# A change to a kernel

A Trainium2 kernel in raw Bass. Each change is traced through the code before it is run; then its result is given, and at the end why.

## The inputs

From the reference program:

~~~python
kernel_name = 'mk_seq_preln_d1_jaxref_r4_0067f9'
~~~

The reference program's inputs, by name, type and shape:

~~~text
L0_attn_x: float32 [2, 2048, 256]
L0_attn_in_proj_w: float32 [1024, 256]
L0_attn_conv_w: float32 [512, 1, 4]
L0_attn_conv_b: float32 [512]
L0_attn_x_proj_w: float32 [33, 512]
L0_attn_A_log: float32 [16]
L0_attn_D: float32 [512]
L0_attn_out_proj_w: float32 [256, 512]
L0_ffn_W_exp: float32 [256, 1024]
L0_ffn_b_exp: float32 [1024]
L0_ffn_up_weights: float32 [10, 512, 2, 2]
L0_ffn_up_bias: float32 [1024]
L0_ffn_down_weights: float32 [10, 512, 2, 2]
L0_ffn_W_con: float32 [1024, 256]
L0_ffn_b_con: float32 [256]
L0_ffn_down_bias: float32 [256]
~~~

## The kernel

This version passes the check below. Parts that the changes do not touch are left out, as marked.

~~~python
from contextlib import ExitStack
import concourse.bass as bass
from concourse import mybir
F32 = mybir.dt.float32
F32R = mybir.dt.float32r
PARTS = ("high", "low")
PASSES = ((0, 0), (0, 1), (1, 0))
ALU = mybir.AluOpType
ACT = mybir.ActivationFunctionType
AXIS_X = mybir.AxisListType.X
P = 128
BATCH = 2
LENGTH = 2048
DM = 256
DI = 512
NS = 16
TAPS = 4
HID = 1024
TILE = 512
TILES = LENGTH // TILE
GR = TILE // P
MB = DM // P
CB = DI // P
HB = HID // P
BL = 16
NB = P // BL
HALO = TAPS - 1
XD = 1 + 2 * NS
SLOT = 32
LOW = 7
# ... lines 31 to 38 stand in the diff
    + [("up", j, 1) for j in range(HB)]
)
SMALL_ORDER = (
    [("ln1T", m, b) for b in range(BATCH) for m in range(MB)]
# ... lines 43 to 45 left out
    + [("ln2T", m, 0) for m in range(MB)]
    + [("ct", 0, 1), ("cbd", 0, 1), ("u", 0, 1), ("cb", 0, 1), ("cb", 1, 1), ("moff", 0, 1)]
    + [("ln2T", m, 1) for m in range(MB)]
)
# ... lines 50 to 56 stand in the diff
    def value(self, k, b, n, ago=0):
        return k * self.total + (b - ago) * self.count + n
class Banks:
    def __init__(self, nc, ctx, name, tiles, order):
        self.tiles, self.order = tiles, order
        self.written = [ctx.enter_context(nc.semaphore(f"{name}{i}_written")) for i in range(len(tiles))]
        self.read = [ctx.enter_context(nc.semaphore(f"{name}{i}_read")) for i in range(len(tiles))]
        self.place, self.products, self.takes = {}, [0] * len(tiles), [0] * len(tiles)
        for n, use in enumerate(order):
            bank = n % len(tiles)
            before = self.takes[bank]
            self.products[bank] += 1
            self.takes[bank] += TAKES.get(use[0], 1)
            self.place[use] = (bank, self.products[bank], before, self.takes[bank])
    def bank(self, use):
        return self.place[use][0]
    def value(self, k, use, ago, of):
        name, i, b = use
        place = self.place[(name, i, (b - ago) % BATCH)]
        total = (self.products if of == "written" else self.takes)[place[0]]
        n = place[{"written": 1, "free": 2, "read": 3}[of]]
        return place[0], (k + (b - ago) // BATCH) * total + n
# ... lines 79 to 81 left out
):
    ctx = ExitStack()
    with ctx:
        def sb(name, shape, dt=F32):
            return ctx.enter_context(nc.sbuf_tensor(name, shape, dt))
        def sem(name):
            return ctx.enter_context(nc.semaphore(name))
        with ExitStack() as under:
            low_w, paths, (wexpT, mixed) = (
                [under.enter_context(nc.sbuf_tensor(f"{name}{i}", shape, F32)) for i in range(2)]
# ... lines 92 to 95 left out
        w_in = [sb(f"w_in_{part}", [P, MB, 2 * DI], F32R) for part in PARTS]
# ... lines 97 to 100 left out
        taps = sb("taps", [P, CB, TAPS])
        tap_bias = sb("tap_bias", [P, CB])
# ... lines 103 to 105 left out
        after = sb("after", [P, P])
# ... lines 107 to 113 left out
        ones = sb("ones", [P, P])
        minus_half = sb("minus_half", [P, GR])
        rate_before = sb("rate_before", [P, NB, NS])
# ... lines 117 to 124 stand in the diff
        state = [sb(f"state{b}", [P, DI]) for b in range(BATCH)]
        state_end = [sb(f"state_end{b}", [NS, DI]) for b in range(BATCH)]
        xdT = sb("xdT", [P, TILE])
# ... lines 128 to 159 left out
        exp_of_one = sb("exp_of_one", [P, 1])
# ... lines 161 to 170 left out
        def tile_of(name, i, b):
            return where[name].tiles[where[name].bank((name, i, b))]
        def written(eng, k, name, i, b, ago=0):
            bank, value = where[name].value(k, (name, i, b), ago, "written")
            eng.wait_ge(where[name].written[bank], value)
        def read(eng, k, name, i, b, ago=0, takes=None):
            bank, value = where[name].value(k, (name, i, b), ago, "read" if takes is None else "free")
            eng.wait_ge(where[name].read[bank], value + (takes or 0))
        def free(eng, k, name, i, b):
            bank, value = where[name].value(k, (name, i, b), 0, "free")
            eng.wait_ge(where[name].read[bank], value)
        def mark_written(ins, name, i, b):
            ins.then_inc(where[name].written[where[name].bank((name, i, b))], 1)
        def mark_read(ins, name, i, b):
            ins.then_inc(where[name].read[where[name].bank((name, i, b))], 1)
        x_loaded = [sem(f"x_loaded{b}") for b in range(BATCH)]
        out_stored = Signal(sem("out_stored"), 16)
        var1 = Signal(sem("var1"), 1)
        rstd1 = Signal(sem("rstd1"), 1)
        norm1 = Signal(sem("norm1"), GR)
# ... lines 191 to 200 stand in the diff
        exp_ready = Signal(sem("exp_ready"), 1)
        dB_ready = Signal(sem("dB_ready"), 1)
        delta_ready = Signal(sem("delta_ready"), 1)
        gap_w_ready = Signal(sem("gap_w_ready"), 1)
        c_placed = Signal(sem("c_placed"), 1)
        bd_ready = Signal(sem("bd_ready"), 1)
        sums_ready = Signal(sem("sums_ready"), 1)
        decays_ready = Signal(sem("decays_ready"), 1)
        group_decay_ready = Signal(sem("group_decay_ready"), 1)
        gaps_ready = Signal(sem("gaps_ready"), 1)
        diag_gaps = Signal(sem("diag_gaps"), 1)
        diag_exp = Signal(sem("diag_exp"), 1)
# ... lines 213 to 218 left out
        first_state = Signal(sem("first_state"), 1)
        states_ready = Signal(sem("states_ready"), 1)
        gated = Signal(sem("gated"), CB)
        x1b_ready = Signal(sem("x1b_ready"), 1)
        hid_high = Signal(sem("hid_high"), HB)
# ... lines 224 to 233 stand in the diff
                eng.sem_inc(s.handle, s.total)
        in_loaded = [sem(f"in_loaded{h}") for h in range(2)]
# ... lines 236 to 245 left out
        made = sem("made")
        taken = [sem(f"taken{i}") for i in range(2)]
        highs = sem("highs")
# ... lines 249 to 295 left out
        def wait_taken(eng, product):
            n = number[product]
            eng.wait_ge(taken[n % 2], n // 2 + 1)
# ... lines 299 to 312 left out
        def wait_mixed(eng, i, n, *blocks):
            eng.wait_ge(mixed_up[i], n * HB + max(blocks) + 1)
# ... lines 315 to 327 left out
        def _(sp):
            def load_first(b):
                sp.dma_start(x_in[b][:, :, :], x[b, 0:TILE, :].rearrange("(c p) d -> p c d", p=P)).then_inc(x_loaded[b], 16)
            load_first(0)
            sp.dma_start(taps[:, :, :], conv_w.rearrange("(g p) o k -> p g (o k)", p=P)).then_inc(conv_loaded, 16)
            sp.dma_start(tap_bias[:, :], conv_b.rearrange("(g p) -> p g", p=P), allow_slow_non_contiguous=True).then_inc(conv_loaded, 16)
# ... lines 334 to 369 left out
        def _(pool):
            start(pool, by_pool)
            count = [0]
            def select(out_ap, in_ap, op, base, cm, pattern):
                pool.affine_select(out=out_ap, in_=in_ap, compare_op=op, fill=0.0, base=base, pattern=pattern,
                                   channel_multiplier=cm).then_inc(mask_steps, 1)
                count[0] += 1
                pool.wait_ge(mask_steps, count[0])
            pool.memset(ident[:, :], 0.0).then_inc(mask_steps, 1)
            pool.memset(minus_half[:, :], -0.5).then_inc(mask_steps, 1)
            count[0] = 2
# ... lines 381 to 388 stand in the diff
                pool.tensor_tensor(rstd[:, slot, :], var_eps[:, slot, :], minus_half[:, :], ALU.pow)\
                    .then_inc(ready.handle, 1)
            rstd_of(1, 0, 0, var1, rstd1)
            pool.wait_ge(masks_made, 1)
            for s in range(LOW):
                rows = 2**(s + 1)
                ins = pool.tensor_copy(perm[0:rows, s, :].rearrange("q (r w) -> q r w", w=rows),
                                       ident[0:rows, 0:rows].unsqueeze(1).to_broadcast([rows, P // rows, rows]))
            ins.then_inc(perm_made, 1)
            pool.memset(ones[:, :], 1.0).then_inc(mask_steps, 1)
            pool.memset(restart[:, :, :], 1.0).then_inc(mask_steps, 1)
            count[0] += 2
            pool.wait_ge(mask_steps, count[0])
# ... lines 402 to 414 left out
            for b in range(BATCH):
                pool.memset(state[b][:, :], 0.0)
                ins = pool.memset(state_end[b][:, :], 0.0)
            ins.then_inc(zeroed, 1)
            steps_done = [0]
            def multiply_paths(i, stages):
                for s in stages:
# ... lines 422 to 427 left out
                    ins = pool.tensor_tensor(wide_as, wide_as,
                                             spread[i][:, at:at + cols].unsqueeze(2).to_broadcast([P, cols, 2**s]), ALU.mult)
                    if s < LOW - 1:
                        steps_done[0] += 1
                        ins.then_inc(path_steps, 1)
                        pool.wait_ge(path_steps, steps_done[0])
                    else:
                        ins.then_inc(paths_ready, 1)
# ... lines 436 to 445 left out
            def place_c(k, b):
                read(pool, k, "xdtok", 0, b)
                written(pool, k, "cb", 1, b, ago=1)
                pool.tensor_tensor(c_place[:, :, :, :],
                                   xd[:, :, 1 + NS:XD].unsqueeze(3).to_broadcast([P, GR, NS, BL]),
                                   row_in_block[:, :].unsqueeze(1).unsqueeze(1).to_broadcast([P, GR, NS, BL]),
                                   ALU.mult).then_inc(c_placed.handle, 1)
            def mask_b(k, b):
                pool.wait_ge(dB_ready.handle, dB_ready.value(k, b, 1))
                written(pool, k, "bd", 0, b, ago=1)
                pool.tensor_tensor(bd_tok[:, :, :, :],
                                   dB[:, :, :].unsqueeze(2).to_broadcast([P, GR, NB, NS]),
                                   before_block[:, :].unsqueeze(1).unsqueeze(3).to_broadcast([P, GR, NB, NS]),
                                   ALU.mult).then_inc(bd_ready.handle, 1)
            def diagonal_gaps(k, b):
                pool.wait_ge(gaps_ready.handle, gaps_ready.value(k, b, 1))
                pool.wait_ge(diag_summed.handle, diag_summed.value(k, b, 1, ago=1))
                pool.tensor_tensor(diag[:, :, :, :],
                                   gaps[:, :, :].unsqueeze(2).to_broadcast([P, GR, NS, BL]),
                                   rates[:, :].unsqueeze(1).unsqueeze(3).to_broadcast([P, GR, NS, BL]),
                                   ALU.mult).then_inc(diag_gaps.handle, 1)
            def weigh_gaps(k, b):
                pool.wait_ge(dB_ready.handle, dB_ready.value(k, b, 1))
# ... lines 469 to 473 left out
            def place_c_block(k, b):
                pool.wait_ge(c_block_ready.handle, c_block_ready.value(k, b, 1))
                written(pool, k, "cbd", 0, b, ago=1)
                pool.tensor_tensor(cbd_tok[:, :, :, :], c_block[:, :, :].unsqueeze(2).to_broadcast([P, GR, NB, NS]),
                                   in_block[:, :].rearrange("p (j u) -> p j u", u=BL)[:, :, 0:1].unsqueeze(1)
                                   .to_broadcast([P, GR, NB, NS]), ALU.mult).then_inc(cbd_ready.handle, 1)
            def diagonal_times_b(k, b):
                pool.wait_ge(diag_exp.handle, diag_exp.value(k, b, 1))
# ... lines 482 to 484 left out
            def residual_with_bias(k, b):
                read(pool, k, "out", 1, b)
                pool.wait_ge(out_stored.handle, out_stored.value(k, b, 16, ago=1))
                pool.tensor_tensor(x1b, x1[:, :, :], bias_out[:, :].unsqueeze(1).to_broadcast([P, GR, DM]),
                                   ALU.add).then_inc(x1b_ready.handle, 1)
# ... lines 490 to 522 left out
        def _(pe):
            def make(product):
# ... lines 525 to 573 left out
                elif name == "w_up":
# ... lines 575 to 581 left out
                        last = pe.matmul(bank[:, g * DM:(g + 1) * DM], paths[DOWN][:, (2 * i + g) * P:(2 * i + g + 1) * P],
                                         con_mixed[:, 2 * i + g, :], start=True, stop=True)
                last.then_inc(made, 1)
            def prepare(step):
                for product in steps[step]:
                    make(product)
                if step == 3:
                    for m in range(MB):
                        wait_taken(pe, ("w_in", m, 1))
                elif step == 4:
                    wait_taken(pe, ("w_x", 0, 0))
                elif step == 8:
                    pe.wait_ge(masks_made, 2)
                    pe.wait_ge(zeroed, 2)
                elif step == 14:
                    for h in range(2):
                        wait_taken(pe, ("w_out", h, 0))
                elif step == 16:
                    for q in range(4):
                        wait_taken(pe, ("w_down", q, 0))
            for banks in (WIDE, SMALL, ACC):
                for handle, total in zip(banks.written, banks.products):
                    pe.sem_inc(handle, total)
            start(pe, [down_steps])
            pe.wait_ge(masks_made, 1)
            def transposes(k, name, b, source, ready):
                for m in range(MB):
                    bank = tile_of(name, m, b)
# ... lines 610 to 612 left out
                            pe.wait_ge(ready.handle, ready.value(k, b, c + 1))
                        last = pe.transpose(bank[:, c * P:(c + 1) * P], source[:, c, m * P:(m + 1) * P], ident[:, :])
                    mark_written(last, name, m, b)
# ... lines 616 to 622 stand in the diff
                    last = pe.matmul(bank[:, :], w_in[w][:, m, e * P:(e + 1) * P], xnT[x][:, m, :],
                                     start=n == 0, stop=n == MB * len(PASSES) - 1)
                mark_written(last, "in", e, b)
            def x_projection(k, b):
                bank = tile_of("xp", 0, b)
                free(pe, k, "xp", 0, b)
                for g in range(CB):
                    pe.wait_ge(xc_ready.handle, xc_ready.value(k, b, g + 1))
                    last = pe.matmul(bank[0:XD, :], w_x[:, g, :], xc[b][:, g, :], start=g == 0, stop=g == CB - 1)
                mark_written(last, "xp", 0, b)
# ... lines 633 to 646 left out
            def step_sums(k, b):
                bank = tile_of("sums", 0, b)
                free(pe, k, "sums", 0, b)
                pe.wait_ge(delta_ready.handle, delta_ready.value(k, b, 1))
# ... lines 651 to 698 left out
            def ssm_output(k, b):
                for pair in ((0, 1), (2, 3)):
# ... lines 701 to 708 left out
                    for g in pair:
                        if g == 0:
                            read(pe, k, "ct", 0, b)
                            pe.wait_ge(first_state.handle, first_state.value(k, b, 1))
# ... lines 713 to 715 left out
            def out_projection(k, b, h):
                bank = tile_of("out", h, b)
                free(pe, k, "out", h, b)
                if h == 0:
                    pe.wait_ge(gated.handle, gated.value(k, b, CB))
# ... lines 721 to 756 left out
            def ffn(k, b, first, last):
                for j in range(first, last):
                    up(k, b, j)
# ... lines 760 to 791 stand in the diff
                x_projection(k, 1)
                beside(13)
                beside(14)
# ... lines 795 to 798 left out
                out_projection(k, 0, 1)
                beside(15)
# ... lines 801 to 807 stand in the diff
                state_inputs(k, 1)
            def second_half(k, last=False):
# ... lines 810 to 818 left out
                transposes(k, "ln2T", 1, xn2, norm2)
# ... lines 820 to 822 left out
                if not last:
                    transposes(k + 1, "ln1T", 0, xn1[0], norm1)
                down(k, 1, HB - 2)
                down(k, 1, HB - 1)
            prepare(0)
            transposes(1, "ln1T", 0, xn1[0], norm1)
            prepare(1)
            for m in range(MB):
                wait_taken(pe, ("w_in", m, 0))
            first_half(1, prepare)
            with pe.Fori(1, TILES) as k:
                second_half(k)
                first_half(k + 1)
            second_half(TILES, last=True)
        @block.scalar
        def _(act):
            act.dma_start(raw_in[:, 0:4, :], in_proj_w[0:DI, :].rearrange("(e p) d -> p e d", p=P)).then_inc(in_loaded[0], 16)
            act.dma_start(raw_in[:, 4:8, :], in_proj_w[DI:2 * DI, :].rearrange("(e p) d -> p e d", p=P)).then_inc(in_loaded[1], 16)
            start(act, by_scalar)
            def receive(product):
# ... lines 843 to 845 left out
                if name in ("w_in", "w_up", "w_down"):
# ... lines 847 to 852 left out
                    act.activation(target, bank, ACT.Copy).then_inc(highs, 1)
                    return
                if name == "w_x":
                    ins = act.activation(w_x[:, :, :].rearrange(flat), bank[:, 0:CB * XD], ACT.Copy)
                elif name == "w_out":
                    ins = act.activation(w_out[:, 2 * i:2 * i + 2, :].rearrange(flat), bank, ACT.Copy)
                elif name == "wexpT":
                    ins = act.activation(wexpT[:, 2 * i:2 * i + 2, 0:DM], bank.rearrange("p (g m) -> p g m", m=DM), ACT.Copy)
                elif name == "low":
                    target = take_low(i, h)
                    width = 512 if h < 3 else low_at[LOW] - low_at[2]
                    ins = act.activation(target, bank[:, 0:width], ACT.Copy)
                elif name == "pathT":
                    ins = act.activation(pathT[:, 4 * i:4 * i + 4, :].rearrange(flat), bank, ACT.Copy)
                else:
                    ins = act.activation(mixed[:, i, :], bank[:, 0:W1], ACT.Copy)
                ins.then_inc(taken[number[product] % 2], 1)
            def scale_blocks(n):
# ... lines 871 to 874 left out
                for g, low, _, weight, _ in mixing(UP, stage):
                    if n:
                        wait_mixed(act, UP, n - 1, *needed_for_first_term(UP, n, g, low))
                    act.activation(target[:, g, :], source[:, low, :], ACT.Copy, scale=weight).then_inc(scaled[UP], 1)
            def prepare(step):
                for product in steps[step]:
                    receive(product)
            def take(k, name, i, b, out_ap, in_ap, last=True, **how):
                written(act, k, name, i, b)
                how.setdefault("func", ACT.Copy)
                ins = act.activation(out_ap, in_ap, how.pop("func"), **how)
                if last:
                    mark_read(ins, name, i, b)
                return ins
            def high_parts(k, name, b, last_use):
# ... lines 890 to 916 stand in the diff
                act.activation(z[b][:, :, :], z[b][:, :, :], ACT.Silu).then_inc(z_ready.handle, 1)
            def take_xd(k, b):
                written(act, k, "xdtok", 0, b, ago=1)
                take(k, "xp", 0, b, xdT[0:XD, :], tile_of("xp", 0, b)[0:XD, :])
            def take_x_tok(k, b, c):
                if c == 0:
                    written(act, k, "y", CB - 1, b, ago=1)
                take(k, "xtok", c, b, x_tok[:, c, :], tile_of("xtok", c, b)[:, :])
            def load_exp_table():
                act.activation(exp_of_one[:, :], ones[:, 0:1], ACT.Exp)
            def exp_abs(k, b):
                act.wait_ge(abs_ready.handle, abs_ready.value(k, b, 1))
                act.activation(soft[:, 1, :], soft[:, 0, :], ACT.Exp, scale=-1.0).then_inc(exp_ready.handle, 1)
            def exp_sums(k, b):
                act.wait_ge(sums_ready.handle, sums_ready.value(k, b, 1))
                act.activation(decays[:, :, :, :].rearrange("p a c n -> p (a c n)"),
                               sums_A[:, :, :].rearrange(flat), ACT.Exp).then_inc(decays_ready.handle, 1)
                read(act, k, "u", 0, b, ago=1)
                act.activation(group_decay[:, :], group_sum[:, :], ACT.Exp).then_inc(group_decay_ready.handle, 1)
# ... lines 936 to 944 left out
            def copy_first_state(k, b):
                read(act, k, "u", 0, b, ago=2)
                written(act, k, "y", CB - 1, b, ago=2)
                act.activation(state[b][0:NS, :], state_end[b][:, :], ACT.Copy).then_inc(first_state.handle, 1)
            def exp_diagonal(k, b):
                act.wait_ge(diag_gaps.handle, diag_gaps.value(k, b, 1))
                whole = diag[:, :, :, :].rearrange("p c n u -> p (c n u)")
                act.activation(whole, whole, ACT.Exp).then_inc(diag_exp.handle, 1)
            def gelu(k, b, j):
                if j >= HRING:
                    act.wait_ge(down_steps.handle, down_steps.value(k, b, j - HRING + 1))
                elif j == HRING - 1:
# ... lines 957 to 959 left out
                take(k, "up", j, b, hid_f32[:, j % HRING, :], tile_of("up", j, b)[:, :], func=ACT.Gelu,
                     bias=bias_up[:, j:j + 1])
# ... lines 962 to 981 stand in the diff
                take_x_tok(k, 0, 0)
                take_x_tok(k, 0, 1)
# ... lines 984 to 1003 stand in the diff
                take_c_block(k, 0)
                copy_z(k, 1, 6)
# ... lines 1006 to 1012 stand in the diff
                scale(1)
                take_xd(k, 1)
                scale(2)
# ... lines 1016 to 1019 left out
                beside(15)
                exp_sums(k, 1)
                beside(16)
                exp_gaps(k, 1)
                copy_z(k, 1, 7)
# ... lines 1025 to 1051 left out
        def _(dve):
            done = [0]
            def link_setup(ins):
                done[0] += 1
                ins.then_inc(vector_setup, 1)
                dve.wait_ge(vector_setup, done[0])
            def group_stats(source, groups):
                for c in groups:
                    ins = dve.bn_stats(stats[:, c, :], source[:, c, :])
                return ins
            def norm_stats(k, b, slot, source, var, link, groups=range(GR)):
                link(group_stats(source, groups))
                dve.memset(carrier[:, :], 0.0)
                for c in range(GR):
                    ins = dve.bn_aggr(mean_var[:, c, :], stats[:, c, :])
                link(ins)
                dve.tensor_scalar(var_eps[:, slot, :], mean_var[:, :, 1], EPS, None, ALU.add).then_inc(var.handle, 1)
            def normalise(k, b, slot, source, target, ready, normed):
                dve.wait_ge(ready.handle, ready.value(k, b, 1))
                for c in range(GR):
                    dve.tensor_scalar(target[:, c, :], source[:, c, :], mean_var[:, c, 0:1],
                                      rstd[:, slot, c:c + 1], ALU.subtract, ALU.mult).then_inc(normed.handle, 1)
            start(dve, by_vector)
            for banks in (WIDE, SMALL, ACC):
                for handle, total in zip(banks.read, banks.takes):
                    dve.sem_inc(handle, total)
# ... lines 1078 to 1098 left out
            def add_blocks(i, n):
                stage, source, target = MIXES[i][n]
                for g, _, high, _, weight in mixing(i, stage):
# ... lines 1102 to 1104 left out
                    dve.scalar_tensor_tensor(target[:, g, :], source[:, high, :], weight, target[:, g, :],
                                             ALU.mult, ALU.add).then_inc(mixed_up[i], 1)
                if n == HIGH - 1:
                    wait_mixed(dve, i, n, HB - 1)
                if (i, n) == (UP, HIGH - 1):
                    dve.tensor_tensor(bias_up[:, :], wexpT[:, :, DM], up_bias_sb[:, :], ALU.add)
            def low_of_ffn(*chosen):
                for name, i, h in chosen:
                    if name == "w_up":
                        low_part((name, i, h), *(w_up[part][:, i, h * 512:(h + 1) * 512] for part in (1, 0)))
# ... lines 1115 to 1129 stand in the diff
                    mark_read(dve.tensor_tensor(xnT[1][:, m, :], tile_of(name, m, b)[:, :],
                                                xnT[0][:, m, :].bitcast(F32), ALU.subtract), name, m, b)
            def low_hidden(k, b, *blocks):
                for j in blocks:
                    dve.wait_ge(hid_high.handle, hid_high.value(k, b, j + 1))
                    dve.tensor_tensor(hid[1][:, j % HRING, :], hid_f32[:, j % HRING, :],
                                      hid[0][:, j % HRING, :].bitcast(F32), ALU.subtract).then_inc(hid_ready.handle, 1)
            def take_x_tok(k, b, c):
                written(dve, k, "y", CB - 1, b, ago=1)
                written(dve, k, "xtok", c, b)
                mark_read(dve.tensor_copy(x_tok[:, c, :], tile_of("xtok", c, b)[:, :]), "xtok", c, b)
            def take_xd(k, b):
# ... lines 1142 to 1146 left out
                dve.scalar_tensor_tensor(soft[:, 0, :], xd[:, :, 0], -1.0, xd[:, :, 0], ALU.mult, ALU.max)\
                    .then_inc(abs_ready.handle, 1)
            def softplus(k, b):
                den, inv, q, sq, p, log_half, relu = (soft[:, n, :] for n in range(2, 9))
                dve.wait_ge(exp_ready.handle, exp_ready.value(k, b, 1))
# ... lines 1152 to 1164 left out
                dve.tensor_tensor(dB[:, :, :], xd[:, :, 1:1 + NS], delta[:, :].unsqueeze(2).to_broadcast([P, GR, NS]),
                                  ALU.mult).then_inc(dB_ready.handle, 1)
                dve.tensor_tensor(dA[:, :, 0:NS], rates[:, :].unsqueeze(1).to_broadcast([P, GR, NS]),
                                  delta[:, :].unsqueeze(2).to_broadcast([P, GR, NS]), ALU.mult)
                dve.tensor_tensor(d_place[:, :, :], row_in_block[:, :].unsqueeze(1).to_broadcast([P, GR, BL]),
                                  delta[:, :].unsqueeze(2).to_broadcast([P, GR, BL]), ALU.mult)\
                    .then_inc(delta_ready.handle, 1)
            def take_sums(k, b):
                bank = tile_of("sums", 0, b)
                written(dve, k, "sums", 0, b)
                dve.wait_ge(group_decay_ready.handle, group_decay_ready.value(k, b, 1, ago=1))
                dve.tensor_copy(group_sum[:, :], bank[:, 12:13])
                dve.tensor_tensor(sums_A[:, :, :], bank[:, 0:3 * GR].unsqueeze(2).to_broadcast([P, 3 * GR, NS]),
                                  rates[:, :].unsqueeze(1).to_broadcast([P, 3 * GR, NS]), ALU.mult)\
                    .then_inc(sums_ready.handle, 1)
# ... lines 1180 to 1187 left out
            def weigh(k, b):
                dve.wait_ge(decays_ready.handle, decays_ready.value(k, b, 1))
# ... lines 1190 to 1194 left out
                dve.tensor_tensor(c_block[:, :, :], c_tok, decays[:, 1, :, :], ALU.mult).then_inc(c_block_ready.handle, 1)
# ... lines 1196 to 1202 left out
            def advance_state(k, b):
                bank = tile_of("u", 0, b)
                dve.wait_ge(group_decay_ready.handle, group_decay_ready.value(k, b, 1))
                written(dve, k, "u", 0, b)
                written(dve, k, "y", CB - 1, b, ago=2)
                dve.wait_ge(first_state.handle, first_state.value(k, b, 1))
                for c in range(GR):
# ... lines 1210 to 1212 left out
                    ins = dve.scalar_tensor_tensor(to, before, group_decay[at:at + NS, :], bank[at:at + NS, :],
# ... lines 1214 to 1216 left out
                    elif c == GR - 2:
                        ins.then_inc(states_ready.handle, 1)
# ... lines 1219 to 1227 left out
            def sum_diagonal(k, b):
                for h in range(2):
                    read(dve, k, "cb", h, b)
                dve.tensor_reduce(diag_sum[:, :, :], diag[:, :, :, :].rearrange("p c n u -> p c u n"), AXIS_X, ALU.add)\
                    .then_inc(diag_summed.handle, 1)
                dve.wait_ge(diag_summed.handle, diag_summed.value(k, b, 1))
            def assemble(k, b):
                written(dve, k, "y", CB - 1, b, ago=1)
                link(dve.tensor_tensor(m_mat[:, :].rearrange("p (c j u) -> p c j u", j=NB, u=BL),
                                       diag_sum[:, :, :].unsqueeze(2).to_broadcast([P, GR, NB, BL]),
                                       block_upto[:, :].rearrange("p (j u) -> p j u", u=BL).unsqueeze(1)
                                       .to_broadcast([P, GR, NB, BL]), ALU.mult))
                written(dve, k, "moff", 0, b)
                mark_read(dve.tensor_tensor(m_mat[:, :], m_mat[:, :], tile_of("moff", 0, b)[:, :], ALU.add), "moff", 0, b)
            def gate(k, b, g):
                if g == 0:
                    written(dve, k, "out", 1, b, ago=1)
                    dve.wait_ge(z_ready.handle, z_ready.value(k, b, 1))
                written(dve, k, "y", g, b)
                mark_read(dve.scalar_tensor_tensor(yg[:, g, :], xc[b][:, g, :], skip[:, g:g + 1],
                                                   tile_of("y", g, b)[:, :], ALU.mult, ALU.add), "y", g, b)
                read(dve, k, "y", g, b)
                dve.tensor_tensor(yg[:, g, :], yg[:, g, :], z[b][:, g, :], ALU.mult).then_inc(gated.handle, 1)
            def first_residual(k, b, h):
# ... lines 1252 to 1254 left out
                mark_read(dve.tensor_tensor(x1[:, 2 * h:2 * h + 2, :],
                                            tile_of("out", h, b)[:, :].rearrange("p (c d) -> p c d", d=DM),
                                            x_in[b][:, 2 * h:2 * h + 2, :], ALU.add), "out", h, b)
                read(dve, k, "out", h, b)
# ... lines 1259 to 1265 left out
            def first_stats(k, b, loaded):
                dve.wait_ge(x_loaded[b], loaded)
                dve.wait_ge(norm2.handle, norm2.value(k, 1, GR))
                dve.wait_ge(norm1.handle, norm1.value(k + 1, b, 0))
                norm_stats(k + 1, b, b, x_in[b], var1, link)
            def first_normalise(k, b):
                written(dve, k, "ln1T", MB - 1, b)
                normalise(k + 1, b, b, x_in[b], xn1[b], rstd1, norm1)
            def final(k, b):
                dve.wait_ge(x1b_ready.handle, x1b_ready.value(k, b, 1))
                written(dve, k, "down", 0, b)
                mark_read(dve.tensor_tensor(x1b, acc[:, :, :], x1b, ALU.add), "down", 0, b)
            at = [None, 0]
            def link(ins):
                at[1] += 1
                ins.then_inc(vector_steps.handle, 1)
                dve.wait_ge(vector_steps.handle, vector_steps.value(at[0], 0, at[1]))
            def first_half(k, add=lambda i, n: None, weights_in_parts=lambda *products: None):
# ... lines 1284 to 1289 stand in the diff
                take_xd(k, 0)
                softplus(k, 0)
                convolve(k, 1, 0)
                take_sums(k, 0)
                convolve(k, 1, 1)
                weigh(k, 0)
                weigh_b(k, 0)
                convolve(k, 1, 2)
# ... lines 1298 to 1303 stand in the diff
                add(DOWN, 0)
                add(UP, 0)
                for g in range(CB):
                    gate(k, 0, g)
                    if g == 1:
                        add(UP, 1)
                        add(DOWN, 1)
                add(UP, 2)
# ... lines 1312 to 1360 left out
            def norm_of_first(b):
# ... lines 1362 to 1364 left out
                dve.wait_ge(norm1.handle, norm1.value(1, b, GR))
# ... lines 1366 to 1396 left out
~~~

## The check

Each version is built for the chip and then run in the instruction-level simulator with its race detector on. The run must end, and the outputs must be finite and agree with the reference within bounds. A version can fail by a data race, a semaphore race, a deadlock, NaN or inf, wrong values, a read of memory that it has not written, or a refusal by the build. The simulator fills memory that was never written with NaN and refuses most reads of bytes that still belong to an earlier tile.

## Change 1, to the kernel above

~~~diff
--- before.py
+++ after.py
@@ -31,8 +31,9 @@
 HIGH = 3
 EPS = 1e-5
 ATANH = [1 / 11, 1 / 9, 1 / 7, 1 / 5, 1 / 3]
+IN_ORDER = ((0, 4, 1, 5, 2, 6, 3, 7), (0, 4, 1, 5, 2, 3, 6, 7))
 WIDE_ORDER = (
-    [("in", e, 0) for e in range(8)] + [("xp", 0, 0)] + [("in", e, 1) for e in range(7)] + [("xp", 0, 1)]
+    [("in", e, 0) for e in IN_ORDER[0]] + [("xp", 0, 0)] + [("in", e, 1) for e in IN_ORDER[1][:7]] + [("xp", 0, 1)]
     + [("y", g, 0) for g in range(CB)] + [("out", 0, 0), ("out", 1, 0), ("in", 7, 1)]
     + [("up", j, 0) for j in range(4)] + [("y", g, 1) for g in range(CB)]
     + [("up", 4, 0), ("out", 0, 1), ("out", 1, 1)] + [("up", j, 0) for j in range(5, HB)]
@@ -50,7 +51,7 @@
 TAKES = {"ln1T": 2, "ln2T": 2}
 RING = 3
 HRING = 2
-FIRST_HALF_STEPS, VECTOR_STEPS = 45, 54
+FIRST_HALF_STEPS, VECTOR_STEPS = 55, 64
 class Signal:
     def __init__(self, handle, count):
         self.handle, self.count, self.total = handle, count, BATCH * count
@@ -117,8 +118,9 @@
         x_in = [sb(f"x_in{b}", [P, GR, DM]) for b in range(BATCH)]
         xn1 = [sb(f"xn1_{b}", [P, GR, DM]) for b in range(BATCH)]
         xnT = [sb(f"xnT_{part}", [P, MB, TILE], F32R) for part in PARTS]
-        xi = sb("xi", [P, CB, HALO + TILE])
-        halo = [sb(f"halo{b}", [P, CB, HALO]) for b in range(BATCH)]
+        tail = [sb(f"tail{b}", [P, CB, 2 * HALO]) for b in range(BATCH)]
+        tail_taps = sb("tail_taps", [P, CB, HALO, HALO])
+        carry = [sb(f"carry{b}", [P, CB, HALO]) for b in range(BATCH)]
         xc = [sb(f"xc{b}", [P, CB, TILE]) for b in range(BATCH)]
         z = [sb(f"z{b}", [P, CB, TILE]) for b in range(BATCH)]
         x_tok = sb("x_tok", [P, GR, DI])
@@ -191,10 +193,8 @@
         var2 = Signal(sem("var2"), 1)
         rstd2 = Signal(sem("rstd2"), 1)
         norm2 = Signal(sem("norm2"), GR)
-        halo_moved = Signal(sem("halo_moved"), 1)
-        halo_saved = Signal(sem("halo_saved"), 1)
-        xi_copied = Signal(sem("xi_copied"), CB)
-        convolved = Signal(sem("convolved"), CB)
+        tapped = Signal(sem("tapped"), CB)
+        carried = Signal(sem("carried"), 1)
         xc_ready = Signal(sem("xc_ready"), CB)
         z_ready = Signal(sem("z_ready"), 1)
         abs_ready = Signal(sem("abs_ready"), 1)
@@ -224,10 +224,10 @@
         hid_ready = Signal(sem("hid_ready"), HB)
         down_steps = Signal(sem("down_steps"), HB - 1)
         vector_steps = Signal(sem("vector_steps"), VECTOR_STEPS // BATCH)
-        by_vector = [var1, norm1, var2, norm2, convolved, abs_ready, dB_ready, delta_ready, sums_ready,
+        by_vector = [var1, norm1, var2, norm2, carried, abs_ready, dB_ready, delta_ready, sums_ready,
                      gaps_ready, diag_summed, c_start_ready, c_block_ready, b_end_ready, states_ready, gated, hid_ready]
-        by_scalar = [halo_moved, xi_copied, xc_ready, z_ready, exp_ready, decays_ready, group_decay_ready, diag_exp,
-                     first_state, halo_saved, hid_high]
+        by_scalar = [tapped, xc_ready, z_ready, exp_ready, decays_ready, group_decay_ready, diag_exp,
+                     first_state, hid_high]
         by_pool = [rstd1, rstd2, c_placed, gap_w_ready, bd_ready, diag_gaps, cbd_ready, diag_times_b, x1b_ready]
         def start(eng, signals):
             for s in signals:
@@ -381,8 +381,9 @@
             pool.wait_ge(mask_steps, count[0])
             pool.affine_select(out=ident[:, :], in_=ident[:, :], compare_op=ALU.not_equal, fill=1.0, base=0,
                                pattern=[[-1, P]], channel_multiplier=1).then_inc(masks_made, 1)
-            pool.memset(halo[0][:, :, :], 0.0)
-            pool.memset(halo[1][:, :, :], 0.0)
+            for b in range(BATCH):
+                pool.memset(carry[b][:, :, :], 0.0)
+                pool.memset(tail[b][:, :, :], 0.0)
             pool.memset(xdT[:, :], 0.0).then_inc(zeroed, 1)
             def rstd_of(k, b, slot, var, ready):
                 pool.wait_ge(var.handle, var.value(k, b, 1))
@@ -616,7 +617,7 @@
             def in_projection(k, b, e):
                 bank = tile_of("in", e, b)
                 free(pe, k, "in", e, b)
-                if e == 0:
+                if e == IN_ORDER[b][0]:
                     for m in range(MB):
                         read(pe, k, "ln1T", m, b)
                 for n, (m, w, x) in enumerate((m, w, x) for m in range(MB) for w, x in PASSES):
@@ -760,32 +761,32 @@
                     if j >= HRING:
                         down(k, b, j - HRING)
             def first_half(k, beside=lambda step: None):
-                for e in range(8):
+                for n, e in enumerate(IN_ORDER[0]):
                     in_projection(k, 0, e)
-                    if e % 2:
-                        beside(2 + e // 2)
+                    if n % 2:
+                        beside(2 + n // 2)
                 transposes(k, "ln1T", 1, xn1[1], norm1)
                 x_projection(k, 0)
                 tokens_first(k, 0)
                 xd_tokens_first(k, 0)
                 beside(6)
-                in_projection(k, 1, 0)
-                in_projection(k, 1, 1)
+                in_projection(k, 1, IN_ORDER[1][0])
+                in_projection(k, 1, IN_ORDER[1][1])
                 beside(7)
-                in_projection(k, 1, 2)
-                in_projection(k, 1, 3)
+                in_projection(k, 1, IN_ORDER[1][2])
+                in_projection(k, 1, IN_ORDER[1][3])
                 beside(8)
                 step_sums(k, 0)
                 beside(9)
-                in_projection(k, 1, 4)
+                in_projection(k, 1, IN_ORDER[1][4])
                 decayed_b(k, 0)
                 beside(10)
-                in_projection(k, 1, 5)
+                in_projection(k, 1, IN_ORDER[1][5])
                 decayed_c_start(k, 0)
                 spread_c(k, 0)
                 beside(11)
                 decayed_c_block(k, 0)
-                in_projection(k, 1, 6)
+                in_projection(k, 1, IN_ORDER[1][6])
                 off_diagonal(k, 0)
                 state_inputs(k, 0)
                 beside(12)
@@ -801,7 +802,7 @@
                 step_sums(k, 1)
                 beside(16)
                 decayed_b(k, 1)
-                in_projection(k, 1, 7)
+                in_projection(k, 1, IN_ORDER[1][7])
                 transposes(k, "ln2T", 0, xn2, norm2)
                 decayed_c_start(k, 1)
                 decayed_c_block(k, 1)
@@ -890,27 +891,25 @@
                 written(act, k, *last_use)
                 for m in range(MB):
                     take(k, name, m, b, xnT[0][:, m, :], tile_of(name, m, b)[:, :])
-            def place_halo(k, b):
-                act.wait_ge(convolved.handle, convolved.value(k, b, CB, ago=1))
-                act.wait_ge(halo_saved.handle, halo_saved.value(k, b, 1, ago=1))
-                act.activation(xi[:, :, 0:HALO], halo[b][:, :, :], ACT.Copy).then_inc(halo_moved.handle, 1)
-                act.wait_ge(halo_moved.handle, halo_moved.value(k, b, 1))
-            def save_halo(k, b):
-                act.wait_ge(xi_copied.handle, xi_copied.value(k, b, CB))
-                act.activation(halo[b][:, :, :], xi[:, :, TILE:TILE + HALO], ACT.Copy).then_inc(halo_saved.handle, 1)
             def first_tap(k, b, e):
                 bank = tile_of("in", e, b)
                 if e == 0:
                     act.wait_ge(gated.handle, gated.value(k, b, CB, ago=2))
                     written(act, k, "xtok", GR - 1, b, ago=2)
-                take(k, "in", e, b, xi[:, e, HALO:], bank[:, :], last=False).then_inc(xi_copied.handle, 1)
-                mark_read(act.activation(xc[b][:, e, :], bank[:, :], ACT.Identity, bias=tap_bias[:, e:e + 1],
-                                         scale=taps[:, e, TAPS - 1:TAPS]), "in", e, b)
+                    act.wait_ge(carried.handle, carried.value(k, b, 1, ago=2))
+                take(k, "in", e, b, xc[b][:, e, :], bank[:, :], last=False, func=ACT.Identity,
+                     bias=tap_bias[:, e:e + 1], scale=taps[:, e, TAPS - 1:TAPS])
+                act.activation(tail[b][:, e, 0:HALO], bank[:, TILE - HALO:TILE], ACT.Copy).then_inc(tapped.handle, 1)
             def copy_z(k, b, e):
                 take(k, "in", e, b, z[b][:, e - CB, :], tile_of("in", e, b)[:, :])
-            def silu_x(k, b):
-                for e in range(CB):
-                    act.wait_ge(convolved.handle, convolved.value(k, b, e + 1))
+            def gate_z(k, b, e):
+                ins = take(k, "in", e, b, z[b][:, e - CB, :], tile_of("in", e, b)[:, :], func=ACT.Silu)
+                if e == 2 * CB - 1:
+                    read(act, k, "in", e, b)
+                    act.activation(exp_of_one[:, :], ones[:, 0:1], ACT.Copy).then_inc(z_ready.handle, 1)
+            def silu_x(k, b, blocks=range(CB)):
+                for e in blocks:
+                    read(act, k, "in", e, b)
                     act.activation(xc[b][:, e, :], xc[b][:, e, :], ACT.Silu).then_inc(xc_ready.handle, 1)
             def silu_z(k, b):
                 read(act, k, "in", 7, b)
@@ -962,20 +961,19 @@
                 read(act, k, "up", j, b)
                 act.activation(hid[0][:, j % HRING, :], hid_f32[:, j % HRING, :], ACT.Copy).then_inc(hid_high.handle, 1)
             def first_half(k, beside=lambda step: None, scale=lambda n: None):
-                place_halo(k, 0)
                 first_tap(k, 0, 0)
+                gate_z(k, 0, 4)
+                beside(2)
                 first_tap(k, 0, 1)
-                beside(2)
+                gate_z(k, 0, 5)
+                beside(3)
                 first_tap(k, 0, 2)
+                gate_z(k, 0, 6)
+                beside(4)
+                silu_x(k, 0, (0, 1))
                 first_tap(k, 0, 3)
-                save_halo(k, 0)
-                beside(3)
-                copy_z(k, 0, 4)
-                copy_z(k, 0, 5)
-                beside(4)
-                silu_x(k, 0)
-                copy_z(k, 0, 6)
-                copy_z(k, 0, 7)
+                gate_z(k, 0, 7)
+                silu_x(k, 0, (2, 3))
                 beside(5)
                 high_parts(k, "ln1T", 1, ("in", 7, 0))
                 take_xd(k, 0)
@@ -984,20 +982,18 @@
                 load_exp_table()
                 beside(6)
                 exp_abs(k, 0)
-                place_halo(k, 1)
                 first_tap(k, 1, 0)
+                copy_z(k, 1, 4)
+                beside(7)
                 first_tap(k, 1, 1)
-                beside(7)
-                first_tap(k, 1, 2)
-                first_tap(k, 1, 3)
-                save_halo(k, 1)
+                copy_z(k, 1, 5)
                 beside(8)
                 exp_sums(k, 0)
                 beside(9)
-                copy_z(k, 1, 4)
+                first_tap(k, 1, 2)
                 exp_gaps(k, 0)
                 beside(10)
-                copy_z(k, 1, 5)
+                first_tap(k, 1, 3)
                 exp_diagonal(k, 0)
                 beside(11)
                 take_c_start(k, 0)
@@ -1006,7 +1002,6 @@
                 copy_first_state(k, 0)
                 beside(12)
                 silu_x(k, 1)
-                silu_z(k, 0)
                 beside(13)
                 beside(14)
                 scale(0)
@@ -1115,15 +1110,23 @@
                     else:
                         low_part((name, i, h), *(w_down[part][:, 2 * i:2 * i + 2, 0:DM] for part in (1, 0)))
             start(dve, [vector_steps])
-            def convolve(k, b, e, chosen=range(TAPS - 2, -1, -1)):
-                read(dve, k, "in", e, b)
-                for tap in chosen:
-                    ins = dve.scalar_tensor_tensor(xc[b][:, e, :], xi[:, e, tap:tap + TILE], taps[:, e, tap:tap + 1],
-                                                   xc[b][:, e, :], ALU.mult, ALU.add)
+            def convolve(k, b, e):
+                bank = tile_of("in", e, b)
+                dve.wait_ge(tapped.handle, tapped.value(k, b, e + 1))
+                link(dve.tensor_tensor(xc[b][:, e, 0:HALO], xc[b][:, e, 0:HALO], carry[b][:, e, :], ALU.add))
+                for tap in range(TAPS - 2, -1, -1):
+                    back = TAPS - 1 - tap
+                    ins = dve.scalar_tensor_tensor(xc[b][:, e, back:TILE], bank[:, 0:TILE - back], taps[:, e, tap:tap + 1],
+                                                   xc[b][:, e, back:TILE], ALU.mult, ALU.add)
                     if tap:
                         link(ins)
                     else:
-                        ins.then_inc(convolved.handle, 1)
+                        mark_read(ins, "in", e, b)
+            def carry_over(k, b):
+                later = bass.AP(tail[b], 0, [[CB * 2 * HALO, P], [2 * HALO, CB], [1, HALO], [1, HALO]])
+                link(dve.tensor_tensor(tail_taps[:, :, :, :], later, taps[:, :, 0:HALO].unsqueeze(2)
+                                       .to_broadcast([P, CB, HALO, HALO]), ALU.mult))
+                dve.tensor_reduce(carry[b][:, :, :], tail_taps[:, :, :, :], AXIS_X, ALU.add).then_inc(carried.handle, 1)
             def low_parts(k, name, b):
                 for m in range(MB):
                     read(dve, k, name, m, b, takes=1)
@@ -1284,6 +1287,7 @@
                 at[:] = [k, 0]
                 for e in range(CB):
                     convolve(k, 0, e)
+                carry_over(k, 0)
                 low_parts(k, "ln1T", 1)
                 take_x_tok(k, 0, 2)
                 take_x_tok(k, 0, 3)
@@ -1298,6 +1302,7 @@
                 diagonal_times_c(k, 0, 0)
                 diagonal_times_c(k, 0, 1)
                 convolve(k, 1, 3)
+                carry_over(k, 1)
                 sum_diagonal(k, 0)
                 assemble(k, 0)
                 advance_state(k, 0)
~~~

### Trace

1. The hunks in order.
 - `IN_ORDER` and `WIDE_ORDER`: the order in which `in` uses take WIDE banks.
 - The step constants go from 45/54 to 55/64.
 - `xi` and `halo` go; `tail`, `tail_taps` and `carry` come.
 - Signals: `halo_moved`, `halo_saved`, `xi_copied` and `convolved` go; `tapped` (4 per batch) and `carried` (1) come. The `by_vector` and `by_scalar` lists follow.
 - Pool: memsets of `carry` and `tail` replace those of `halo`.
 - PE: the ln1T wait moves to `IN_ORDER[b][0]`; `first_half` issues blocks in the new order, with `beside` keyed on position.
 - ACT: `first_tap` rewritten, `gate_z` added, `silu_x` takes blocks, `silu_z(k, 0)` dropped, calls reordered.
 - DVE: `convolve` reads PSUM; `carry_over` added after block 3 of each batch.

2. Link count. The old `convolve` linked taps 2 and 1: 2 x 8 = 16 per k. The new one links the carry add and taps 2 and 1: 3 x 8 = 24, plus one link in each of two `carry_over` calls: 26. The growth is 10, and 45 to 55 and 54 to 64 both match.

3. Is the convolution arithmetic right? Tap 2 has back = 1, so xc[1:512] += bank[0:511]·w2. Tap 0 has back = 3. The missing heads come from `later[i][j]` = tail[i+j]. Row 0 is x[-3]w0 + x[-2]w1 + x[-1]w2; row 1 is x[-2]w0 + x[-1]w1 + 0; row 2 is x[-1]w0. Slots 3 to 5 stay zero because ACT writes only `0:HALO`. The AP has partition step 24, one row of `tail`, then three free dims: legal by the Trainium skill's SBUF page, which takes partitions from dim 0 alone. The values are right.

4. `carry` and `tail` initial bytes. Pool clears them before `rstd_of(1, 0, 0, var1, rstd1)`. DVE's first `norm1` increment follows its wait on `rstd1`, PE's transposes follow `norm1`, and ACT's tail copy follows PE. Both readers and the ACT writer are behind the memsets.

5. Reuse of `tail`. ACT waits `carried.value(k, b, 1, ago=2)`: k=1, b=0 gives 2-2+1 = 1, and `start` preloads 2. For k=2, b=0 it gives 3, which is the value after the k=1, b=0 reduce. The last trip, k=4, b=1, gives 8-1+1 = 8, reached by the reduce of k=3, b=1 (2·3+1+1). `carry` is rewritten and read on DVE, with linked instructions in between (next batch's convolve, or `assemble`). This holds.

6. Bank handoff. ACT reads the bank twice, and the second read raises `tapped`; DVE waits `tapped` to e+1 (k=1, b=0, e=0: 8+1 = 9 over a preload of 8). Then DVE reads three times and only the last does `mark_read`. One take per use remains, as `TAKES` says. `silu_x` waits `read` on that take. ACT and DVE do not meet in the bank.

7. Could the engines wait on each other for batch 1? PE issues 0, 4, 1, 5, sums, 2, 3, 6; ACT takes 0, 4, 1, 5, `exp_sums`, 2, 3; DVE runs convolve 0, `take_sums`, convolve 1, `weigh`, convolve 2. `weigh` needs `exp_sums`, which needs `take_sums`, which precedes it. No cycle shows. The number of WIDE tiles is left out.

8. Who orders the weights for block 4 at k = 1? `in_projection` reads `w_in[w][:, m, e * P:(e + 1) * P]`; e = 4 reads columns 512 to 639, the second half of 2·DI = 1024. Before `first_half(1, prepare)` PE waits only `wait_taken(pe, ("w_in", m, 0))`. The wait for `("w_in", m, 1)` is in `prepare` under `step == 3`.
 - Earlier order: e = 0, 1, `beside(2)`, 2, 3, `beside(3)`, then 4. The wait came before block 4.
 - New order: n=0 is e=0, n=1 is e=4, `beside(2)`, n=2 is e=1, n=3 is e=5, then `beside(3)`.
 Blocks 4 and 5 are now multiplied before the wait. The `taken` counters of (m, 0) name other products.

9. Could another line close step 8? The `steps` table and the waits inside `make` are left out. If the (m, 1) products are made in step 1, ACT writes the high part and DVE the low part while PE may read: unordered. If they are made in step 2 or 3, ACT reaches `beside(2)` only after `gate_z(k, 0, 4)`, which waits for PE's block 4, so the read is of columns nobody has written. Only an implied wait, such as one through later products needing the same product bank before step 2, would save it; no printed line shows one.

10. `gate_z` at e = 7 reads `ones[:, 0:1]` and writes `exp_of_one`. Pool fills `ones` after `rstd_of(1, 0, ...)` and after the `perm` copies. The first ACT read of `ones` in `first_half` used to be `load_exp_table`, behind `high_parts(k, "ln1T", 1, ...)`, which depends on batch 1's norm and so on a later Pool `rstd`. Now the read comes before that `high_parts`, at k = 1. The batch 0 chain covers Pool only up to `rstd1`, which precedes the memset of `ones`. Whether ACT waits on Pool elsewhere in its set-up is in left-out lines; on the printed lines this read is unordered with the memset.

11. `z[0]` reuse: `first_tap` for e = 0 waits `gated` with ago=2 and precedes `gate_z(k, 0, 4)` on ACT, so the overwrite is behind DVE's reads. `z_ready` still rises once per batch: `gate_z` 7 for batch 0, `silu_z` for batch 1.

12. Weighing. The steady-state protocol is sound; the first trip is not. The reordering moves blocks 4 and 5 ahead of the step-3 wait for the second half of `w_in`, and moves an ACT read of `ones` ahead of the chain that ordered it. The first is an access without an order, and concerns weights that two other engines are still producing; whether the second lacks one depends on left-out lines. A data race is the expected first failure; a read of unwritten weight columns is the alternative if those products are made in step 2 or later. A pass would need implied waits in unprinted set-up lines.

Verdict before the run: it fails with a data race (chance of passing: 14 in 100).

### Result

The version failed with a data race.

~~~text
RaceCondition: Single-core race (core 0)
READ(w_in_high) without proper synchronization with prior op WRITE(w_in_high) which is Activation instruction #7, but this READ is only synchronized with Activation instructions through #6.
Prior Instruction I-2364 : ACT Activation wait:S[made]>=3 out=[dt.float32r@w_in_high_set+512:[[2048, 128], [1, 512]]] in=[dt.float32@acc_set:[[1024, 128], [1, 512]], 0, 1, 0] func=ActivationFunctionType.Copy  update:S[highs]++1
Current Instruction I-488 :  PE Matmult wait:S[wide1_read]>=15 out=[dt.float32@wide1_set:[[512, 128], [1, 512]]] in=[dt.float32r@xnT_high_set:[[1024, 128], [1, 512]], dt.float32r@w_in_high_set+512:[[2048, 128], [1, 128]]] start_tensor_calc=True stop_tensor_calc=False tile_size=(128, 128) tile_position=(0, 0) 
Prior Instruction Traceback:
  File 
~~~

## Trying a fix

Step 8 found this fault: `w_in_high_set+512` is the first column of block 4, PE's I-488 reads it, and ACT's I-2364 (`made>=3`, ACT #7) writes it, while PE is ordered only through #6. This repair puts the step-3 wait before block 4, with steps 2 and 3 early on both engines. Step 10's `ones` read is removed too.

~~~diff
--- before.py
+++ after.py
@@ -764,5 +764,8 @@
                 for n, e in enumerate(IN_ORDER[0]):
                     in_projection(k, 0, e)
-                    if n % 2:
+                    if n == 0:
+                        beside(2)
+                        beside(3)
+                    elif n in (5, 7):
                         beside(2 + n // 2)
                 transposes(k, "ln1T", 1, xn1[1], norm1)
@@ -907,5 +910,5 @@
                 if e == 2 * CB - 1:
                     read(act, k, "in", e, b)
-                    act.activation(exp_of_one[:, :], ones[:, 0:1], ACT.Copy).then_inc(z_ready.handle, 1)
+                    act.activation(z[b][:, e - CB, 0:1], z[b][:, e - CB, 0:1], ACT.Copy).then_inc(z_ready.handle, 1)
             def silu_x(k, b, blocks=range(CB)):
                 for e in blocks:
@@ -963,9 +966,9 @@
             def first_half(k, beside=lambda step: None, scale=lambda n: None):
                 first_tap(k, 0, 0)
+                beside(2)
+                beside(3)
                 gate_z(k, 0, 4)
-                beside(2)
                 first_tap(k, 0, 1)
                 gate_z(k, 0, 5)
-                beside(3)
                 first_tap(k, 0, 2)
                 gate_z(k, 0, 6)
~~~

PE now passes `wait_taken` for both (m, 1) products before block 4, and ACT receives steps 2 and 3 before it waits for that block, whichever of these steps makes them. The marker copies a `z` column in place after the wait on its own write, so `ones` is not read. The risk is a left-out step that needs DVE past the first convolution, or a later hidden fault in bank order; a pass is more likely than not. Chance of passing: 69 in 100.

The patched version passed the check.

The run confirms that steps 2 and 3 ahead of block 4 close the race; the patched version was not run on a chip. The patch cures the fault. ACT's copy of a `w_in` product raises `highs`, and the line that raises `taken` for it is left out, so that the wait covers the copy rests on the run. On the first trip PE now issues steps 2 and 3 ahead of block 4. No run tested the `gate_z` edit alone.

## Why change 1 failed

The rule comes from the Trainium skill's architecture page: engines run independently and are ordered only by semaphores. The matmul's own bank wait orders the bank, not the weights. Before the change, e ran from 0 to 3 first, and `beside(3)` put the wait on `("w_in", m, 1)` ahead of block 4. A chip is exposed too, since PE could multiply by columns not yet written at the first trip; not run.

The trace in hindsight. The trace's verdict was right, and step 8 decided it.

The result settles step 9's doubt for the product in the message: no implied wait closes the read. That write is recorded as a prior instruction, so in this run these columns of `w_in_high` were already written when block 4 read them. Where `("w_in", 1, 1)` is made stays in left-out lines.

Step 7 leaned on the left-out WIDE tile count, and the passing run shows no deadlock. Step 10, the early read of `ones` in `gate_z`, stays undecided: the message does not reach it, and the patched version's `gate_z` no longer has that read.

To carry over. When a change moves a use of data that another engine writes, locate for each moved use the wait that orders it after that write, directly or through a chain of other waits, and check that this order still holds in the new place.
